# A change to a kernel

A Trainium2 kernel in raw Bass. Each change is traced through the code before it is run; then its result is given, and at the end why.

## The inputs

From the reference program:

~~~python
kernel_name = 'mk_adj_preln_d2_adj_r2_9ce8bd'
~~~

The reference program's inputs, by name, type and shape:

~~~text
x: float32 [2048, 512]
adj: float32 [2048, 2048]
L1_gnn_adj_scaling_factor: float32 []
L1_gnn_weight: float32 [512, 512]
L1_gnn_wgt_alpha: float32 []
L1_gnn_act_alpha: float32 []
L1_gnn_act_alpha2: float32 []
~~~

## The kernel

This version passes the check below. Lines that stand in the diff are not repeated here, as marked.

~~~python
from contextlib import ExitStack
import concourse.bass as bass
from concourse import mybir
ALU = mybir.AluOpType
ACT = mybir.ActivationFunctionType
AX_X = mybir.AxisListType.X
F32 = mybir.dt.float32
F32R = mybir.dt.float32r
BF16 = mybir.dt.bfloat16
P = 128
GROUP = 4
RING = 2
STAGE = 4
LN_EPS = 1e-5
ACT_LEVELS = 15.0
WGT_LEVELS = 7.0
ROUND = 12582912.0
FREE = 1
TINY = 2.0 ** -100
def chain_plans(starts):
    plans = {"act": {}, "dve": {}, "pe": {}}
    for j, s in enumerate(starts):
        for eng, parts in (("dve", ((s, 0), (s + 1, 1), (s + 2, 2), (s + 6, 3))),
                           ("act", ((s, 0), (s + 1, 1), (s + 4, 2), (s + 6, 3))),
                           ("pe", ((s + 2, 2), (s + 4, 3)))):
            for k, part in parts:
                plans[eng].setdefault(k, []).append((j, part))
    return plans
def wait_for(eng, sem, value):
    if isinstance(value, int) and value <= 0:
        return
    eng.wait_ge(sem, value)
def gnn_layers_kernel(
    nc: bass.Bass,
    x: bass.AP,
    adj: bass.AP,
    weight: bass.AP,
    params: bass.AP,
    out: bass.AP,
):
    N, D = x.shape
    NB = N // P
    NG = NB // GROUP
    DC = D // P
    GC = GROUP * P
    STEPS = NG * NB
    assert N % (P * GROUP) == 0 and D == 512 and NB == NG * GROUP and DC == GROUP
    u_dram = nc.dram_tensor("u_scratch", [N, D], F32).ap()
    x1_dram = nc.dram_tensor("x1_scratch", [N, D], F32).ap()
    adj_rows = adj.rearrange("(k p) n -> p k n", p=P)
    x_rows = x.rearrange("(k p) d -> p k d", p=P)
    u_rows = u_dram.rearrange("(k p) d -> p k d", p=P)
    x1_rows = x1_dram.rearrange("(k p) d -> p k d", p=P)
    out_rows = out.rearrange("(k p) d -> p k d", p=P)
    w_rows = weight.rearrange("(c p) n -> p c n", p=P)
    plans = chain_plans([1, 4, 6, 9])
    last_plans = chain_plans([1, 3, 5, 7])
    LINKS_LAYERNORM = 6
    LINKS_CHAINS = 10 * GROUP
    with ExitStack() as ctx:
        def sb(name, shape, dt, where=ctx):
            return where.enter_context(nc.sbuf_tensor(name, shape, dt))
        def pb(name, shape, dt):
            return ctx.enter_context(nc.psum_tensor(name, shape, dt))
        def sem(name):
            return ctx.enter_context(nc.semaphore(name))
        adjT = sb("adjT", [P, NB, N], F32)
# ... lines 68 to 73 stand in the diff
        ipar = sb("ipar", [P, 4], F32)
        delta = sb("delta", [P, 4], F32)
        kappa = sb("kappa", [P, 1], F32)
        dinv = sb("dinv", [P, NB], F32)
        stats = sb("stats", [P, GROUP, 6], F32)
        mv = sb("mv", [P, GROUP, 2], F32)
        var_ = sb("var_", [P, NB], F32)
        root = sb("root", [P, NB], F32)
# ... lines 82 to 113 stand in the diff
        a_loaded = [sem(f"a_loaded{i}") for i in range(STAGE)]
        ident_made = sem("ident_made")
        ident_zeroed = sem("ident_zeroed")
        ones_made = sem("ones_made")
        a_rowsummed = sem("a_rowsummed")
        bank_filled = [sem(f"bank_filled{i}") for i in range(GROUP)]
        bank_drained = [sem(f"bank_drained{i}") for i in range(GROUP)]
        w_stat = sem("w_stat")
        w_total = sem("w_total")
        w_mean = sem("w_mean")
        var_made = sem("var_made")
# ... lines 125 to 130 stand in the diff
        b_loaded = [sem(f"b_loaded{i}") for i in range(STAGE)]
        b_formed = sem("b_formed")
        hi_made = sem("hi_made")
        lo_made = sem("lo_made")
        vhi_made = sem("vhi_made")
        vlo_made = sem("vlo_made")
        steps_done = sem("steps_done")
        acc_ready = sem("acc_ready")
        acc_drained = sem("acc_drained")
        u_made = sem("u_made")
        u_stored = sem("u_stored")
        u_loaded = [sem(f"u_loaded{i}") for i in range(NG)]
        xr_loaded = [sem(f"xr_loaded{i}") for i in range(GROUP)]
        x1_stored = [sem(f"x1_stored{i}") for i in range(GROUP)]
        x1_loaded = [sem(f"x1_loaded{i}") for i in range(GROUP)]
        out_stored = [sem(f"out_stored{i}") for i in range(GROUP)]
        h2_made = sem("h2_made")
        h2q_made = sem("h2q_made")
        h2qT_ready = sem("h2qT_ready")
# ... lines 150 to 168 stand in the diff
                    wait_for(sp, a_rowsummed, piece - STAGE + 1)
# ... lines 170 to 181 stand in the diff
                    wait_for(sp, lo_made, step(0, q, k) - STAGE + 1)
                    sp.dma_start(b_stage[:, k % STAGE, :],
                                 adj_rows[:, k, bass.ds(q * GC, GC)]).then_inc(b_loaded[k % STAGE], 16)
                    if k == 7 and not (isinstance(q, int) and q == 0):
                        store_u(q - 1)
            def store_u(q):
                sp.wait_ge(u_made, GROUP * (q + 1))
                sp.dma_start(u_rows[:, bass.ds(q * GROUP, GROUP), :], rows[:, :, :]).then_inc(u_stored, 16)
            load_b(0)
            with sp.Fori(1, NG) as q:
                load_b(q)
            for g in range(NG - 1):
                sp.wait_ge(vlo_made, step(0, NG - 1, GROUP * (g + 1)))
                sp.wait_ge(vhi_made, step(0, NG - 1, GROUP * (g + 1)))
                if g == 0:
                    sp.wait_ge(u_stored, 16 * (FREE + NG - 1))
                sp.dma_start(vec[:, g * GROUP:(g + 1) * GROUP, :],
                             u_rows[:, g * GROUP:(g + 1) * GROUP, :]).then_inc(u_loaded[g], 16)
            store_u(NG - 1)
            sp.wait_ge(u_stored, 16 * (FREE + NG))
            sp.wait_ge(vlo_made, STEPS)
            sp.wait_ge(vhi_made, STEPS)
            sp.dma_start(vec[:, NB - GROUP:NB, :], u_rows[:, NB - GROUP:NB, :]).then_inc(u_loaded[NG - 1], 16)
            for j in range(GROUP):
                sp.dma_start(rows[:, j, :], x_rows[:, j, :]).then_inc(xr_loaded[j], 16)
            def store_x1(q):
                for j in range(GROUP):
                    sp.wait_ge(acc_drained, GROUP * (NG + q) + j + 1)
                    sp.dma_start(x1_rows[:, bass.ds(q * GROUP + j, 1), :], rows[:, j:j + 1, :]
                                 ).then_inc(x1_stored[j], 16)
            with sp.Fori(1, NG) as q:
                store_x1(q - 1)
                for j in range(GROUP):
                    sp.wait_ge(sq_made, GROUP * (q - 1) + j + 1)
                    sp.dma_start(rows[:, j:j + 1, :], x_rows[:, bass.ds(q * GROUP + j, 1), :]
                                 ).then_inc(xr_loaded[j], 16)
            store_x1(NG - 1)
            for j in range(GROUP):
                sp.wait_ge(sq_made, GROUP * (NG - 1) + j + 1)
                sp.wait_ge(x1_stored[j], 16 * NG)
                sp.dma_start(rows[:, j, :], x1_rows[:, j, :]).then_inc(x1_loaded[j], 16)
            def store_out(q):
                for j in range(GROUP):
                    sp.wait_ge(acc_drained, GROUP * (2 * NG + q) + j + 1)
                    sp.dma_start(out_rows[:, bass.ds(q * GROUP + j, 1), :], rows[:, j:j + 1, :]
                                 ).then_inc(out_stored[j], 16)
            with sp.Fori(1, NG) as q:
                store_out(q - 1)
                for j in range(GROUP):
                    sp.wait_ge(out_stored[j], 16 * q)
                    sp.dma_start(rows[:, j:j + 1, :], x1_rows[:, bass.ds(q * GROUP + j, 1), :]
                                 ).then_inc(x1_loaded[j], 16)
            store_out(NG - 1)
            for j in range(GROUP):
                sp.wait_ge(out_stored[j], 16 * NG)
        @block.gpsimd
        def _(pool):
            nc.gpsimd.memset(ident32[:, :], 0.0).then_inc(ident_zeroed, 1)
            nc.gpsimd.memset(ident16[:, :], 0.0).then_inc(ident_zeroed, 1)
            nc.gpsimd.memset(ones[:, :], 1.0).then_inc(ones_made, 1)
            pool.wait_ge(ident_zeroed, 2)
            for m in (ident32, ident16):
                nc.gpsimd.affine_select(out=m[:, :], in_=m[:, :], compare_op=ALU.not_equal, fill=1.0,
                                        base=0, pattern=[[-1, P]], channel_multiplier=1
                                        ).then_inc(ident_made, 1)
            def split_low(phase, q):
                for k in range(NB):
                    n = step(phase, q, k)
                    pool.wait_ge(vhi_made, n + 1)
                    wait_for(pool, steps_done, n - RING + 1)
                    nc.gpsimd.tensor_tensor(vlo[:, k % RING, :], vec[:, k, :], vhi32[:, k % RING, :],
                                            ALU.subtract).then_inc(vlo_made, 1)
            for phase in range(2):
                split_low(phase, 0)
# ... lines 256 to 262 stand in the diff
        def _(act):
# ... lines 264 to 317 stand in the diff
                    nc.scalar.activation(rows[:, j, :], rows[:, j, :], ACT.Relu, bias=nbias[:, 0:1],
                                         scale=rs[:, 0:1]).then_inc(h2_made, 1)
                elif part == 2:
                    act.wait_ge(h2qT_ready, i + FREE + 1)
                    act.wait_ge(sup_ready, i + FREE)
                    nc.scalar.activation(h2qT[:, :, :], t16[:, 0:D].rearrange("p (c r) -> p c r", c=DC),
                                         ACT.Copy).then_inc(h2qT_made, 1)
                else:
                    act.wait_ge(sup_ready, i + FREE + 1)
                    nc.scalar.activation(rows[:, j, :], sup[:, :], ACT.Relu, scale=delta[:, 2:3]
# ... lines 328 to 334 stand in the diff
            with act.Fori(1, NG) as q:
                group(0, q, {})
            group(1, 0, {})
            with act.Fori(1, NG) as q:
                group(1, q, plans["act"], q - 1)
            group(2, 0, last_plans["act"], NG - 1)
            with act.Fori(1, NG) as q:
                group(2, q, {})
        @block.vector
        def _(dve):
            links = [0, 0]
            rounds = [0]
            def link(ins):
                links[1] += 1
                ins.then_inc(link_sem, 1)
                dve.wait_ge(link_sem, rounds[0] + links[0] + links[1])
            def links_close(times, per=None):
                assert per is None or links[1] == per, links
                links[0] += links[1] * times
                links[1] = 0
                rounds[0] = 0
            def rsqrt(width, requests):
                v, y, a = var_[:, 0:width], rs[:, 0:width], newton[:, 0:width]
                dve.wait_ge(root_made, requests)
                link(nc.vector.reciprocal(y, root[:, 0:width]))
                link(nc.vector.tensor_tensor(a, y, v, ALU.mult))
                link(nc.vector.tensor_tensor(a, a, y, ALU.mult))
                link(nc.vector.tensor_scalar(a, a, -0.5, 1.5, ALU.mult, ALU.add))
                link(nc.vector.tensor_tensor(y, y, a, ALU.mult))
            dve.wait_ge(params_loaded, 16)
            link(nc.vector.reciprocal(ipar[:, :], par[:, :]))
            link(nc.vector.tensor_scalar(delta[:, 0:1], par[:, 2:3], 1.0 / ACT_LEVELS, None, ALU.mult))
            link(nc.vector.tensor_scalar(delta[:, 1:2], par[:, 1:2], 1.0 / WGT_LEVELS, None, ALU.mult))
            link(nc.vector.tensor_tensor(delta[:, 2:3], delta[:, 0:1], delta[:, 1:2], ALU.mult))
# ... lines 369 to 419 stand in the diff
                phase0(rg)
            links_close(NG - 1, LINKS_LAYERNORM)
            for b in range(GROUP):
                dve.wait_ge(bank_drained[b], NG * NG)
            dve.wait_ge(a_rowsummed, NG * NG)
            link(nc.vector.tensor_reduce(out=rowsum[:, :], in_=rowpart[:, :, :].rearrange("p c b -> p b c"),
                                         op=ALU.add, axis=AX_X))
            link(nc.vector.tensor_reduce(out=colsum[:, :], in_=colpart[:, :].rearrange("p (c b) -> p b c", c=NG),
                                         op=ALU.add, axis=AX_X))
# ... lines 429 to 453 stand in the diff
                    dve.wait_ge(acc_ready, (GROUP - 1) * (phase * NG + q) + b + 1)
                else:
                    dve.wait_ge(steps_done, step(phase, q, NB))
            def drain(phase, q):
                for b in range(GROUP):
                    wait_bank(phase, q, b)
                    if phase == 0:
                        if b == 0:
                            dve.wait_ge(u_stored, 16 * (q + FREE))
                        nc.vector.scalar_tensor_tensor(
                            out=rows[:, b:b + 1, :], in0=acc[:, b:b + 1, :], scalar=0.5,
                            in1=vec[:, bass.ds(q * GROUP + b, 1), :],
                            op0=ALU.mult, op1=ALU.add).then_inc(acc_drained, 1)
                    elif phase == 1:
                        dve.wait_ge(xr_loaded[b], 16 * (q + 1))
                        nc.vector.tensor_tensor(rows[:, b, :], rows[:, b, :], acc[:, b, :], ALU.add
                                                ).then_inc(acc_drained, 1)
                    else:
                        dve.wait_ge(x1_loaded[b], 16 * (q + 1))
                        nc.vector.scalar_tensor_tensor(
                            out=rows[:, b, :], in0=acc[:, b, :], scalar=kappa[:, 0:1], in1=rows[:, b, :],
                            op0=ALU.mult, op1=ALU.add).then_inc(acc_drained, 1)
            def scale_u(q):
                for b in range(GROUP):
                    dve.wait_ge(acc_drained, GROUP * q + b + 1)
                    nc.vector.tensor_scalar(rows[:, b, :], rows[:, b, :], dinv[:, bass.ds(q * GROUP + b, 1)],
                                            None, ALU.mult).then_inc(u_made, 1)
            def quantise(tile, inverse, result):
                link(nc.vector.tensor_scalar(tile, tile, inverse, 1.0, ALU.mult, ALU.min))
                link(nc.vector.tensor_scalar(tile, tile, ACT_LEVELS, ROUND, ALU.mult, ALU.add))
                return nc.vector.tensor_scalar(result, tile, -ROUND, None, ALU.add)
            def chain(g, j, part):
                i = g * GROUP + j
                if part == 0:
                    dve.wait_ge(acc_drained, NG * GROUP + i + 1)
                    nc.vector.bn_stats(out=stats[:, 0, :], in_=rows[:, j, :])
                    dve.drain()
                    link(nc.vector.bn_aggr(out=mv[:, 0, :], in_=stats[:, 0, :]))
# ... lines 492 to 498 stand in the diff
                elif part == 2:
                    dve.wait_ge(h2_made, i + 1)
                    dve.wait_ge(h2qT_ready, i + FREE)
                    quantise(rows[:, j, :], ipar[:, 2:3], h2q[:, :]).then_inc(h2q_made, 1)
                else:
                    dve.wait_ge(sup_made, i + FREE + 1)
                    quantise(rows[:, j:j + 1, :], ipar[:, 3:4], sq[:, bass.ds(i, 1), :]
                             ).then_inc(sq_made, 1)
            def group(phase, q, drained, plan, g=None):
                if not isinstance(q, int):
                    rounds[0] = (q - 1) * LINKS_CHAINS
                for k in range(0, NB, 2):
                    if phase == 0:
                        form_b(q, k)
                        form_b(q, k + 1)
                    split_low(phase, q, k)
                    if k == 0 and drained:
                        drain(*drained)
# ... lines 517 to 527 stand in the diff
            links_close(1, 0)
            with dve.Fori(1, NG) as q:
                group(1, q, (1, q - 1), plans["dve"], q - 1)
            links_close(NG - 1, LINKS_CHAINS)
            group(2, 0, (1, NG - 1), last_plans["dve"], NG - 1)
            links_close(1, LINKS_CHAINS)
            with dve.Fori(1, NG) as q:
                group(2, q, (2, q - 1), {})
            drain(2, NG - 1)
        @block.tensor
        def _(pe):
# ... lines 539 to 550 stand in the diff
                    pe.wait_ge(a_loaded[cg], 16 * (rg + 1))
                    for kk in range(GROUP):
                        wait_for(pe, bank_drained[kk], piece)
                        for r in range(GROUP):
                            ins = nc.tensor.transpose(bank[kk][:, r * P:(r + 1) * P],
                                                      a_stage[:, cg, r, kk * P:(kk + 1) * P], ident32[:, :])
                        ins.then_inc(bank_filled[kk], 1)
            phase0(0)
            with pe.Fori(1, NG) as rg:
# ... lines 560 to 584 stand in the diff
                    elif last:
                        ins.then_inc(acc_ready, 1)
            def chain(i, part):
                if part == 2:
                    pe.wait_ge(h2q_made, i + 1)
                    pe.wait_ge(h2qT_made, i + FREE)
                    for c in range(DC):
                        ins = nc.tensor.transpose(t16[:, c * P:(c + 1) * P], h2q[:, c * P:(c + 1) * P],
                                                  ident16[:, :])
                    ins.then_inc(h2qT_ready, 1)
                elif part == 3:
                    pe.wait_ge(h2qT_made, i + FREE + 1)
                    pe.wait_ge(sup_made, i + FREE)
                    for c in range(DC):
                        ins = nc.tensor.matmul(sup[:, :], h2qT[:, c, :], wq[:, c, :],
                                               start=c == 0, stop=c == DC - 1)
                    ins.then_inc(sup_ready, 1)
# ... lines 602 to 613 stand in the diff
            group(2, 0, last_plans["pe"], NG - 1)
            with pe.Fori(1, NG) as q:
                group(2, q, {})
_OUTS = [((2048, 512), "float32")]
def kernel(**inputs):
    import numpy as _np
    import concourse.bacc as _bacc
    from concourse import mybir as _mybir
    from concourse.bass_utils import run_bass_kernel_spmd as _run
    def scalar(name):
        return _np.asarray(inputs[name]).reshape(1, 1)
    params = _np.ascontiguousarray(_np.broadcast_to(_np.concatenate(
        [scalar("L1_gnn_adj_scaling_factor"), scalar("L1_gnn_wgt_alpha"), scalar("L1_gnn_act_alpha"),
         scalar("L1_gnn_act_alpha2")], axis=1), (P, 4)))
    given = {"x": inputs["x"], "adj": inputs["adj"], "weight": inputs["L1_gnn_weight"], "params": params}
    nc = _bacc.Bacc("TRN2", target_bir_lowering=False, num_devices=1)
    arrays, args = {}, []
    for name, a in given.items():
        a = _np.ascontiguousarray(a)
        arrays[f"in_{name}_dram"] = a
        args.append(nc.dram_tensor(f"in_{name}_dram", a.shape, _mybir.dt.from_np(a.dtype), kind="ExternalInput").ap())
    for i, (shape, dtype) in enumerate(_OUTS):
        dt = _mybir.dt.from_np(_np.dtype(dtype))
        args.append(nc.dram_tensor(f"out_{i}_dram", shape, dt, kind="ExternalOutput").ap())
    gnn_layers_kernel(nc, *args)
    r = _run(nc, [arrays], core_ids=[0])
    return r.results[0]["out_0_dram"]
~~~

## The check

Each version is built for the chip and then run in the instruction-level simulator with its race detector on. The run must end, and the outputs must be finite and agree with the reference within bounds. A version can fail by a data race, a semaphore race, a deadlock, NaN or inf, wrong values, a read of memory that it has not written, or a refusal by the build. The simulator fills memory that was never written with NaN and refuses most reads of bytes that still belong to an earlier tile.

## Change 1, to the kernel above

~~~diff
--- before.py
+++ after.py
@@ -68,6 +68,8 @@
         with ExitStack() as left:
             vec = sb("vec", [P, NB, D], F32, left)
         sq_wide = sb("sq_wide", [P, NB, D], F32R)
+        with ExitStack() as before_wq:
+            ones = sb("ones", [P, P], F32, before_wq)
         wq = sb("wq", [P, DC, D], BF16)
         ident16 = sb("ident16", [P, P], BF16)
         par = sb("par", [P, 4], F32)
@@ -82,32 +84,40 @@
         rs = sb("rs", [P, NB], F32)
         newton = sb("newton", [P, NB], F32)
         nbias = sb("nbias", [P, GROUP], F32)
+        wst = sb("wst", [P, 2 * DC + 2], F32)
+        rowpart = sb("rowpart", [P, NG, NB], F32)
+        colpart = sb("colpart", [P, NG * NB], F32)
+        rowsum = sb("rowsum", [P, NB], F32)
+        colsum = sb("colsum", [P, NB], F32)
+        deg = sb("deg", [P, NB], F32)
         with ExitStack() as early:
             a_stage = sb("a_stage", [P, STAGE, GROUP, GC], F32, early)
-            w_sb = sb("w_sb", [P, DC, D], F32, early)
             ident32 = sb("ident32", [P, P], F32, early)
-            ones = sb("ones", [P, P], F32, early)
-            rowpart = sb("rowpart", [P, NG, NB], F32, early)
-            colpart = sb("colpart", [P, NG * NB], F32, early)
-            rowsum = sb("rowsum", [P, NB], F32, early)
-            colsum = sb("colsum", [P, NB], F32, early)
-            deg = sb("deg", [P, NB], F32, early)
-            wst = sb("wst", [P, 8], F32, early)
-        hi = sb("hi", [P, RING, GC], F32R)
-        lo = sb("lo", [P, RING, GC], F32R)
-        vhi = sb("vhi", [P, RING, D], F32R)
-        vlo = sb("vlo", [P, RING, D], F32R)
+        halves = sb("halves", [P, 4 * RING, D], F32R)
+        hi, lo, vhi, vlo = (halves[:, i * RING:(i + 1) * RING, :] for i in range(4))
+        hi_wide, lo_wide = (halves[:, i * 2 * RING:(i + 1) * 2 * RING, :] for i in range(2))
         rows = sb("rows", [P, GROUP, D], F32)
         h2q = sb("h2q", [P, D], BF16)
         h2qT = sb("h2qT", [P, DC, P], BF16)
         with ExitStack() as first:
             b_stage = sb("b_stage", [P, STAGE, GC], F32, first)
+            w_sb = sb("w_sb", [P, DC, D], F32, first)
         sq = sb("sq", [P, NB, D], BF16)
         acc = pb("acc", [P, GROUP, D], F32)
         bank = [pb(f"bank{i}", [P, GC], F32) for i in range(GROUP)]
         sup = bank[0]
         t16 = bank[1][:, :].bitcast(BF16)
-        hi32, vhi32 = hi[:].bitcast(F32), vhi[:].bitcast(F32)
+        vhi32 = vhi.bitcast(F32)
+        def step(phase, q, k):
+            return phase * STEPS + q * NB + k
+        def slots(phase, q, k):
+            n = step(phase, q, k)
+            if phase < 2:
+                return hi[:, k % RING, :], lo[:, k % RING, :], n - RING + 1
+            free = n - 2 * RING + 1
+            if isinstance(q, int):
+                free = max(free, min(n - RING + 1, 2 * STEPS))
+            return hi_wide[:, k % (2 * RING), :], lo_wide[:, k % (2 * RING), :], free
         params_loaded = sem("params_loaded")
         w_loaded = sem("w_loaded")
         x_loaded = sem("x_loaded")
@@ -125,6 +135,7 @@
         root_made = sem("root_made")
         norm_made = sem("norm_made")
         h_made = sem("h_made")
+        dinv_made = sem("dinv_made")
         g_made = sem("g_made")
         wq_made = sem("wq_made")
         link_sem = sem("link_sem")
@@ -150,19 +161,15 @@
         h2qT_made = sem("h2qT_made")
         sup_ready = sem("sup_ready")
         sup_made = sem("sup_made")
+        sq_widened_act = sem("sq_widened_act")
         sq_widened = sem("sq_widened")
         sq_made = sem("sq_made")
-        def step(phase, q, k):
-            return phase * STEPS + q * NB + k
+        root_degree, root_weights, root_block = NG + 1, NG + 2, NG + 3
         block = ctx.enter_context(nc.Block())
         @block.sync
         def _(sp):
             sp.sem_inc(u_stored, FREE * 16)
             def load_adj(rg):
-                if not isinstance(rg, int):
-                    sp.wait_ge(x_loaded, 16 * rg)
-                sp.dma_start(vec[:, bass.ds(rg * GROUP, GROUP), :],
-                             x_rows[:, bass.ds(rg * GROUP, GROUP), :]).then_inc(x_loaded, 16)
                 for cg in range(NG):
                     piece = rg * NG + cg
                     wait_for(sp, bank_filled[GROUP - 1], piece - STAGE + 1)
@@ -170,12 +177,16 @@
                     sp.dma_start(a_stage[:, cg, :, :],
                                  adj_rows[:, bass.ds(rg * GROUP, GROUP), cg * GC:(cg + 1) * GC]
                                  ).then_inc(a_loaded[cg], 16)
+                if not isinstance(rg, int):
+                    sp.wait_ge(x_loaded, 16 * rg)
+                sp.dma_start(vec[:, bass.ds(rg * GROUP, GROUP), :],
+                             x_rows[:, bass.ds(rg * GROUP, GROUP), :]).then_inc(x_loaded, 16)
             load_adj(0)
             with sp.Fori(1, NG) as rg:
                 load_adj(rg)
+            sp.dma_start(w_sb[:, :, :], w_rows).then_inc(w_loaded, 16)
             sp.wait_ge(bank_filled[GROUP - 1], NG * NG)
             sp.wait_ge(a_rowsummed, NG * NG)
-            sp.wait_ge(wq_made, 1)
             def load_b(q):
                 for k in range(NB):
                     wait_for(sp, hi_made, step(0, q, k) - STAGE + 1)
@@ -256,7 +267,7 @@
                 with pool.Fori(1, NG) as q:
                     split_low(phase, q)
             pool.wait_ge(vhi_made, 2 * STEPS)
-            for k in range(NB):
+            for k in range(NB // 2, NB):
                 pool.wait_ge(sq_made, k + 1)
                 nc.gpsimd.tensor_copy(sq_wide[:, k, :], sq[:, k, :]).then_inc(sq_widened, 1)
         @block.scalar
@@ -264,54 +275,71 @@
             act.sem_inc(h2qT_made, FREE)
             act.sem_inc(sup_made, FREE)
             act.dma_start(par[:, :], params[:, :]).then_inc(params_loaded, 16)
-            act.dma_start(w_sb[:, :, :], w_rows).then_inc(w_loaded, 16)
-            act.wait_ge(w_loaded, 16)
-            nc.scalar.activation(acc[:, :, :], w_sb[:, :, :], ACT.Copy, accum_out=wst[:, 0:1]
-                                 ).then_inc(w_stat, 1)
-            act.wait_ge(w_mean, 1)
-            nc.scalar.activation(acc[:, :, :], w_sb[:, :, :], ACT.Square, bias=wst[:, 2:3],
-                                 accum_out=wst[:, 1:2]).then_inc(w_stat, 1)
             def take_root(count, width):
                 act.wait_ge(var_made, count)
                 nc.scalar.activation(root[:, 0:width], var_[:, 0:width], ACT.Sqrt).then_inc(root_made, 1)
-            take_root(1, 1)
             def phase0(rg):
-                take_root(rg + 2, GROUP)
+                for cg in range(NG):
+                    for kk in range(GROUP):
+                        kb = cg * GROUP + kk
+                        act.wait_ge(bank_filled[kk], rg * NG + cg + 1)
+                        nc.scalar.activation(adjT[:, kb, bass.ds(rg * GC, GC)], bank[kk][:, :], ACT.Copy,
+                                             accum_out=colpart[:, bass.ds(rg * NB + kb, 1)]
+                                             ).then_inc(bank_drained[kk], 1)
+                take_root(rg + 1, GROUP)
                 act.wait_ge(norm_made, rg + 1)
                 for j in range(GROUP):
                     tile = vec[:, bass.ds(rg * GROUP + j, 1), :]
                     nc.scalar.activation(tile, tile, ACT.Relu, bias=nbias[:, j:j + 1],
                                          scale=rs[:, j:j + 1]).then_inc(h_made, 1)
-                for cg in range(NG):
-                    for kk in (0, 2):
-                        kb = cg * GROUP + kk
-                        act.wait_ge(bank_filled[kk], rg * NG + cg + 1)
-                        nc.scalar.activation(adjT[:, kb, bass.ds(rg * GC, GC)], bank[kk][:, :], ACT.Copy,
-                                             accum_out=colpart[:, bass.ds(rg * NB + kb, 1)]
-                                             ).then_inc(bank_drained[kk], 1)
             phase0(0)
             with act.Fori(1, NG) as rg:
                 phase0(rg)
-            take_root(NG + 2, NB)
+            take_root(root_degree, NB)
+            act.wait_ge(dinv_made, 1)
             def split_high(phase, q, k):
                 n = step(phase, q, k)
-                wait_for(act, steps_done, n - RING + 1)
+                hi_slot, _, free = slots(phase, q, k)
+                static = isinstance(q, int)
+                if phase == 0 and static:
+                    nc.scalar.activation(vec[:, k, :], vec[:, k, :], ACT.Copy, scale=dinv[:, k:k + 1]
+                                         ).then_inc(g_made, 1)
+                wait_for(act, steps_done, free)
+                if phase < 2:
+                    if phase == 0 and static:
+                        act.wait_ge(g_made, k + 1)
+                    if phase == 1 and static and k % GROUP == 0:
+                        act.wait_ge(u_loaded[k // GROUP], 16)
+                    nc.scalar.activation(vhi[:, k % RING, :], vec[:, k, :], ACT.Copy).then_inc(vhi_made, 1)
                 if phase == 0:
                     act.wait_ge(b_formed, n + 1)
                     piece = b_stage[:, k % STAGE, :]
                 else:
                     piece = adjT[:, k, bass.ds(q * GC, GC)]
-                nc.scalar.activation(hi[:, k % RING, :], piece, ACT.Copy).then_inc(hi_made, 1)
-                if phase < 2:
-                    if phase == 0 and isinstance(q, int):
-                        act.wait_ge(g_made, k + 1)
-                    if phase == 1 and isinstance(q, int) and k % GROUP == 0:
-                        act.wait_ge(u_loaded[k // GROUP], 16)
-                    nc.scalar.activation(vhi[:, k % RING, :], vec[:, k, :], ACT.Copy).then_inc(vhi_made, 1)
+                nc.scalar.activation(hi_slot, piece, ACT.Copy).then_inc(hi_made, 1)
+            def weight_sums(k):
+                if 2 <= k < 2 + DC:
+                    if k == 2:
+                        act.wait_ge(w_loaded, 16)
+                    nc.scalar.activation(bank[3][:, :], w_sb[:, k - 2, :], ACT.Copy,
+                                         accum_out=wst[:, k - 2:k - 1]).then_inc(w_stat, 1)
+                elif 8 <= k < 8 + DC:
+                    if k == 8:
+                        act.wait_ge(w_mean, 1)
+                    nc.scalar.activation(bank[3][:, :], w_sb[:, k - 8, :], ACT.Square,
+                                         bias=wst[:, 2 * DC:2 * DC + 1],
+                                         accum_out=wst[:, DC + k - 8:DC + k - 7]).then_inc(w_stat, 1)
+                elif k == 13:
+                    take_root(root_weights, 1)
+            def widen(k):
+                if k == 0:
+                    act.wait_ge(vlo_made, 2 * STEPS)
+                act.wait_ge(sq_made, k + 1)
+                nc.scalar.activation(sq_wide[:, k, :], sq[:, k, :], ACT.Copy).then_inc(sq_widened_act, 1)
             def chain(g, j, part):
                 i = g * GROUP + j
                 if part == 0:
-                    take_root(NG + 3 + i, 1)
+                    take_root(root_block + i, 1)
                 elif part == 1:
                     act.wait_ge(norm_made, NG + 1 + i)
                     act.wait_ge(x1_stored[j], 16 * (g + 1))
@@ -328,7 +356,11 @@
                                          ).then_inc(sup_made, 1)
             def group(phase, q, plan, g=None):
                 for k in range(NB):
+                    if phase == 2 and isinstance(q, int) and k < NB // 2:
+                        widen(k)
                     split_high(phase, q, k)
+                    if phase == 0 and isinstance(q, int):
+                        weight_sums(k)
                     for j, part in plan.get(k, ()):
                         chain(g, j, part)
             group(0, 0, {})
@@ -369,51 +401,30 @@
             link(nc.vector.tensor_scalar(delta[:, 3:4], par[:, 3:4], 1.0 / ACT_LEVELS, None, ALU.mult))
             link(nc.vector.tensor_tensor(kappa[:, :], par[:, 0:1], ipar[:, 0:1], ALU.mult))
             link(nc.vector.tensor_tensor(kappa[:, :], kappa[:, :], delta[:, 3:4], ALU.mult))
-            dve.wait_ge(w_total, 1)
-            nc.vector.tensor_scalar(wst[:, 2:3], bank[0][:, 0:1], -1.0 / (D * D), None, ALU.mult
-                                    ).then_inc(w_mean, 1)
-            dve.wait_ge(w_total, 2)
-            nc.vector.tensor_scalar(var_[:, 0:1], bank[0][:, 1:2], 1.0 / (D * D - 1), None, ALU.mult
-                                    ).then_inc(var_made, 1)
-            dve.wait_ge(var_made, 1)
-            rsqrt(1, 1)
-            wf = w_sb[:, :, :]
-            link(nc.vector.tensor_scalar(wf, wf, wst[:, 2:3], rs[:, 0:1], ALU.add, ALU.mult))
-            link(nc.vector.tensor_scalar(wf, wf, ipar[:, 1:2], 1.0, ALU.mult, ALU.min))
-            link(nc.vector.tensor_scalar(wf, wf, -1.0, WGT_LEVELS, ALU.max, ALU.mult))
-            nc.vector.tensor_scalar(wq[:, :, :], wf, ROUND, -ROUND, ALU.add, ALU.add).then_inc(wq_made, 1)
             links_close(1)
             def phase0(rg):
+                for cg in range(NG):
+                    dve.wait_ge(a_loaded[cg], 16 * (rg + 1))
+                    nc.vector.tensor_reduce(out=rowpart[:, cg, bass.ds(rg * GROUP, GROUP)],
+                                            in_=a_stage[:, cg, :, :], op=ALU.add, axis=AX_X
+                                            ).then_inc(a_rowsummed, 1)
                 dve.wait_ge(x_loaded, 16 * (rg + 1))
                 if not isinstance(rg, int):
                     rounds[0] = (rg - 1) * LINKS_LAYERNORM
                     dve.wait_ge(h_made, GROUP * rg)
                 for j in range(GROUP):
-                    ins = nc.vector.bn_stats(out=stats[:, j, :], in_=vec[:, bass.ds(rg * GROUP + j, 1), :]
-                                             .rearrange("p a d -> p (a d)"))
+                    nc.vector.bn_stats(out=stats[:, j, :], in_=vec[:, bass.ds(rg * GROUP + j, 1), :]
+                                       .rearrange("p a d -> p (a d)"))
                 dve.drain()
                 for j in range(GROUP):
                     ins = nc.vector.bn_aggr(out=mv[:, j, :], in_=stats[:, j, :])
                 link(ins)
                 nc.vector.tensor_scalar(var_[:, 0:GROUP], mv[:, :, 1], LN_EPS, None, ALU.add
                                         ).then_inc(var_made, 1)
-                rsqrt(GROUP, rg + 2)
+                rsqrt(GROUP, rg + 1)
                 nc.vector.scalar_tensor_tensor(out=nbias[:, :], in0=mv[:, :, 0], scalar=-1.0,
                                                in1=rs[:, 0:GROUP],
                                                op0=ALU.mult, op1=ALU.mult).then_inc(norm_made, 1)
-                for cg in range(NG):
-                    piece = rg * NG + cg
-                    dve.wait_ge(a_loaded[cg], 16 * (rg + 1))
-                    nc.vector.tensor_reduce(out=rowpart[:, cg, bass.ds(rg * GROUP, GROUP)],
-                                            in_=a_stage[:, cg, :, :], op=ALU.add, axis=AX_X
-                                            ).then_inc(a_rowsummed, 1)
-                    for kk in (1, 3):
-                        kb = cg * GROUP + kk
-                        dve.wait_ge(bank_filled[kk], piece + 1)
-                        nc.vector.tensor_scalar(adjT[:, kb, bass.ds(rg * GC, GC)], bank[kk][:, :], 1.0, None,
-                                                ALU.mult, ALU.add,
-                                                accum_out=colpart[:, bass.ds(rg * NB + kb, 1)]
-                                                ).then_inc(bank_drained[kk], 1)
             phase0(0)
             links_close(1, LINKS_LAYERNORM)
             with dve.Fori(1, NG) as rg:
@@ -429,25 +440,40 @@
             link(nc.vector.tensor_tensor(deg[:, :], rowsum[:, :], colsum[:, :], ALU.add))
             link(nc.vector.tensor_scalar(deg[:, :], deg[:, :], 0.5, 1.0, ALU.mult, ALU.add))
             nc.vector.tensor_scalar(var_[:, :], deg[:, :], TINY, None, ALU.max).then_inc(var_made, 1)
-            dve.wait_ge(var_made, NG + 2)
-            rsqrt(NB, NG + 2)
-            link(nc.vector.scalar_tensor_tensor(out=dinv[:, :], in0=deg[:, :], scalar=0.0, in1=rs[:, :],
-                                                op0=ALU.is_gt, op1=ALU.mult))
-            dve.wait_ge(h_made, NB)
-            for k in range(NB):
-                nc.vector.tensor_scalar(vec[:, k, :], vec[:, k, :], dinv[:, k:k + 1], None, ALU.mult
-                                        ).then_inc(g_made, 1)
+            rsqrt(NB, root_degree)
+            nc.vector.scalar_tensor_tensor(out=dinv[:, :], in0=deg[:, :], scalar=0.0, in1=rs[:, :],
+                                           op0=ALU.is_gt, op1=ALU.mult).then_inc(dinv_made, 1)
             links_close(1)
+            def weights(k):
+                mean, total, wf = wst[:, 2 * DC:2 * DC + 1], wst[:, 2 * DC + 1:2 * DC + 2], w_sb[:, :, :]
+                if k == 7:
+                    dve.wait_ge(w_total, 1)
+                    link(nc.vector.tensor_reduce(out=total, in_=bank[0][:, 0:DC], op=ALU.add, axis=AX_X))
+                    nc.vector.tensor_scalar(mean, total, -1.0 / (D * D), None, ALU.mult
+                                            ).then_inc(w_mean, 1)
+                elif k == 13:
+                    dve.wait_ge(w_total, 2)
+                    link(nc.vector.tensor_reduce(out=total, in_=bank[0][:, DC:2 * DC], op=ALU.add, axis=AX_X))
+                    nc.vector.tensor_scalar(var_[:, 0:1], total, 1.0 / (D * D - 1), None, ALU.mult
+                                            ).then_inc(var_made, 1)
+                elif k == 14:
+                    rsqrt(1, root_weights)
+                    link(nc.vector.tensor_scalar(wf, wf, mean, rs[:, 0:1], ALU.add, ALU.mult))
+                    link(nc.vector.tensor_scalar(wf, wf, ipar[:, 1:2], 1.0, ALU.mult, ALU.min))
+                elif k == 15:
+                    link(nc.vector.tensor_scalar(wf, wf, -1.0, WGT_LEVELS, ALU.max, ALU.mult))
+                    nc.vector.tensor_scalar(wq[:, :, :], wf, ROUND, -ROUND, ALU.add, ALU.add
+                                            ).then_inc(wq_made, 1)
             def form_b(q, k):
                 dve.wait_ge(b_loaded[k % STAGE], 16 * (q * (NB // STAGE) + k // STAGE + 1))
                 nc.vector.tensor_tensor(b_stage[:, k % STAGE, :], b_stage[:, k % STAGE, :],
                                         adjT[:, k, bass.ds(q * GC, GC)], ALU.add).then_inc(b_formed, 1)
             def split_low(phase, q, k):
-                n = step(phase, q, k)
+                hi_slot, lo_slot, free = slots(phase, q, k)
                 piece = b_stage[:, k % STAGE, :] if phase == 0 else adjT[:, k, bass.ds(q * GC, GC)]
-                dve.wait_ge(hi_made, n + 1)
-                wait_for(dve, steps_done, n - RING + 1)
-                nc.vector.tensor_tensor(lo[:, k % RING, :], piece, hi32[:, k % RING, :], ALU.subtract
+                dve.wait_ge(hi_made, step(phase, q, k) + 1)
+                wait_for(dve, steps_done, free)
+                nc.vector.tensor_tensor(lo_slot, piece, hi_slot.bitcast(F32), ALU.subtract
                                         ).then_inc(lo_made, 1)
             def wait_bank(phase, q, b):
                 if b < GROUP - 1:
@@ -492,7 +518,7 @@
                     nc.vector.tensor_scalar(var_[:, 0:1], mv[:, 0, 1:2], LN_EPS, None, ALU.add
                                             ).then_inc(var_made, 1)
                 elif part == 1:
-                    rsqrt(1, NG + 3 + i)
+                    rsqrt(1, root_block + i)
                     nc.vector.scalar_tensor_tensor(out=nbias[:, 0:1], in0=mv[:, 0, 0:1], scalar=-1.0,
                                                    in1=rs[:, 0:1], op0=ALU.mult, op1=ALU.mult
                                                    ).then_inc(norm_made, 1)
@@ -517,11 +543,15 @@
                     for j, part in plan.get(k, ()):
                         chain(g, j, part)
                     split_low(phase, q, k + 1)
+                    if phase == 0 and isinstance(q, int):
+                        weights(k)
+                        weights(k + 1)
                     if k == 0 and drained and drained[0] == 0:
                         scale_u(drained[1])
                     for j, part in plan.get(k + 1, ()):
                         chain(g, j, part)
             group(0, 0, None, {})
+            links_close(1)
             with dve.Fori(1, NG) as q:
                 group(0, q, (0, q - 1), {})
             group(1, 0, (0, NG - 1), {})
@@ -539,12 +569,7 @@
             pe.sem_inc(h2qT_ready, FREE)
             pe.sem_inc(sup_ready, FREE)
             pe.wait_ge(ones_made, 1)
-            for s in range(2):
-                pe.wait_ge(w_stat, s + 1)
-                nc.tensor.matmul(bank[0][:, s:s + 1], ones[:, :], wst[:, s:s + 1], start=True, stop=True
-                                 ).then_inc(w_total, 1)
             pe.wait_ge(ident_made, 2)
-            pe.wait_ge(var_made, 1)
             def phase0(rg):
                 for cg in range(NG):
                     piece = rg * NG + cg
@@ -560,25 +585,28 @@
                 phase0(rg)
             def mm_step(phase, q, k):
                 n = step(phase, q, k)
-                s = k % RING
+                hi_slot, lo_slot, _ = slots(phase, q, k)
                 pe.wait_ge(hi_made, n + 1)
                 if phase < 2:
                     pe.wait_ge(vhi_made, n + 1)
                     pe.wait_ge(vlo_made, n + 1)
-                    moving = vhi[:, s, :]
+                    moving = vhi[:, k % RING, :]
                 else:
                     if isinstance(q, int):
-                        pe.wait_ge(sq_widened, k + 1)
+                        if k < NB // 2:
+                            pe.wait_ge(sq_widened_act, k + 1)
+                        else:
+                            pe.wait_ge(sq_widened, k - NB // 2 + 1)
                     moving = sq_wide[:, k, :]
                 pe.wait_ge(lo_made, n + 1)
                 first, last = k == 0, k == NB - 1
                 for b in range(GROUP):
-                    hi_b, lo_b = hi[:, s, b * P:(b + 1) * P], lo[:, s, b * P:(b + 1) * P]
+                    hi_b, lo_b = hi_slot[:, b * P:(b + 1) * P], lo_slot[:, b * P:(b + 1) * P]
                     if first:
                         wait_for(pe, acc_drained, GROUP * (phase * NG + q - 1) + b + 1)
                     nc.tensor.matmul(acc[:, b, :], hi_b, moving, start=first, stop=False)
                     if phase < 2:
-                        nc.tensor.matmul(acc[:, b, :], hi_b, vlo[:, s, :], start=False, stop=False)
+                        nc.tensor.matmul(acc[:, b, :], hi_b, vlo[:, k % RING, :], start=False, stop=False)
                     ins = nc.tensor.matmul(acc[:, b, :], lo_b, moving, start=False, stop=last)
                     if b == GROUP - 1:
                         ins.then_inc(steps_done, 1)
@@ -602,12 +630,19 @@
             def group(phase, q, plan, g=None):
                 for k in range(NB):
                     mm_step(phase, q, k)
+                    if phase == 0 and isinstance(q, int) and k in (5, 11):
+                        total_weights(1 + k // 6)
                     for j, part in plan.get(k, ()):
                         chain(g * GROUP + j, part)
-            pe.wait_ge(wq_made, 1)
+            def total_weights(count):
+                cols = slice((count - 1) * DC, count * DC)
+                pe.wait_ge(w_stat, count * DC)
+                nc.tensor.matmul(bank[0][:, cols], ones[:, :], wst[:, cols], start=True, stop=True
+                                 ).then_inc(w_total, 1)
             group(0, 0, {})
             with pe.Fori(1, NG) as q:
                 group(0, q, {})
+            pe.wait_ge(wq_made, 1)
             group(1, 0, {})
             with pe.Fori(1, NG) as q:
                 group(1, q, plans["pe"], q - 1)
~~~

### Trace

**1. Inventory in diff order.**
- `ones` moves to a freed slot ahead of `wq`. `wst`, `rowpart`, `colpart`, `rowsum`, `colsum` and `deg` leave `early`; `wst` has 10 columns.
- `halves` replaces hi/lo/vhi/vlo, `w_sb` joins `first`, and `slots()` gives phase 2 a four-deep ring.
- New semaphores are `dinv_made` and `sq_widened_act`; root counts are renumbered.
- SP loads adj before x, then loads `w_sb`, and drops its `wq_made` wait.
- Pool widens blocks 8..15 only.
- - ACT drains all banks, scales vec by dinv, sums the weights into `wst` with `bank[3]` as scratch, and widens blocks 0..7.
- DVE drops its drains, the vec scaling and the early weight work; `weights(k)` runs inside group(0,0).
- PE calls `total_weights` at k = 5 and 11 and waits `wq_made` before phase 1.

**2. Space, bytes per partition.** adjT 131072, vec/sq_wide 32768, wq 4096, ident16 256: 168192. par, ipar, delta 48, kappa 4, dinv 64, stats 96, mv 32, var_/root/rs/newton 256, nbias 16: 516. wst 40, rowpart 256, colpart 256, three of 64: 744. The tail is halves 16384 + rows 8192 + h2q 1024 + h2qT 1024 + max(b_stage 8192 + w_sb 8192, sq 16384) = 43008, above `early` at 33280. The total is 212460. The Trainium skill's SBUF page gives about 208 KiB usable, 212992. The margin is a few hundred bytes; padding each tensor to 32 bytes adds 116 and to 64 adds 340. It fits.

**3. Overlays in the tail.** a_stage covers 0..32768 and ident32 up to 33280. b_stage covers 26624..34816, w_sb 34816..43008. Does the early `w_sb` load, issued with no wait, hit a_stage or ident32? 34816 > 33280, so no. b_stage slot 3 covers ident32, but `sp.wait_ge(bank_filled[GROUP - 1], NG * NG)` means the last transposes are complete, and `a_rowsummed` 16 covers DVE's reads. halves is first written after `act.wait_ge(dinv_made, 1)`, which DVE reaches only after bank_drained and a_rowsummed reach 16. sq overwrites w_sb only in chain part 3, after sup_made, behind PE's `wq_made` wait.

**4. `ones` under `wq`.** Pool writes ones and PE waits `ones_made`. The last read is total_weights(2). DVE writes wq at k=15, after `dve.wait_ge(w_total, 2)` at k=13. Ordered.

**5. Phase 0 counts.** SP's piece 7 needs bank_filled[3] >= 4 and a_rowsummed >= 4, all from rg=0, and x(1) follows it; no cycle. PE's transpose waits bank_drained[kk] >= piece, now incremented by ACT alone, 16 per bank. ACT drains 16 banks, then `take_root(rg + 1, GROUP)`; DVE reaches var_made rg+1 from a_loaded and x_loaded without needing ACT beyond h_made 4·rg. var_made runs 1..4, then 5 = root_degree, 6 = root_weights, 7+i = root_block+i. LINKS_LAYERNORM stays 1+5 = 6.

**6. Removed `dve.wait_ge(h_made, NB)`.** Does DVE overwrite rs while ACT's Relu reads it? rsqrt waits root_made 5, and that Sqrt follows the Relus on ACT, whose queue the Trainium skill's PSUM page calls strict FIFO. DVE no longer scales vec. ACT's in-place scaling follows dinv_made, which depends on that same root_made 5. The removed `var_made` wait is covered by the root_made wait in rsqrt.

**7. Vec scaling and the order of vhi and hi.** At k=0 ACT scales vec[0], increments g_made to 1, waits g_made 1, writes vhi, then hi. Dynamic q uses the already scaled vec. In phase 1 vhi at k=12 waits u_loaded[3], which needs scale_u(3). DVE reaches that after split_low of k=0 and 1, whose hi pieces ACT has issued after u_loaded[0] only. u_loaded[0] needs store_u(2), issued inside load_b(3). No cycle.

**8. Weight work in group(0,0).** ACT sums at k=2..5, so w_stat reaches 4. PE waits 4 after step 5 and writes bank[0] columns 0..3. DVE's k=6 iteration needs hi 7, which ACT issues before blocking at k=8 on w_mean; weights(7) then waits w_total 1 and increments w_mean. ACT squares at k=8..11, w_stat 8; PE writes columns 4..7 after step 11. weights(13) needs split_low(13), hence hi_made 14; ACT issues that before `take_root(6, 1)`. DVE's k=14 pass needs hi 14 and 15, issued once var_made is 6; its rsqrt waits root_made 6. No deadlock.

**9. PSUM banks in that work.** PE's second write to bank[0] follows w_stat 8, hence w_mean, hence DVE's linked reduce of columns 0..3. DVE reads columns 4..7 after w_total 2. sup shares bank[0], but its matmuls follow `pe.wait_ge(wq_made, 1)`. bank[3] takes only ACT's scratch after its last drain; its four-byte fp32 writes are legal. The second `start=True` clears bits, not data, and no other group is open in that bank.

**10. Weight operands.** `wst[:, 8:9]` holds -mean; Square uses it as bias and DVE as the add scalar. The four column totals are reduced to one, divided by D² and D²-1. The mean's later DVE read lies behind w_total 2, which depends on w_mean. The extra links are folded by `links_close(1)` after group(0,0), so the later `links_close(1, 0)` still sees 0.

**11. Ring switch, risky place.** In phase 2, n=128: free = max(125, min(127, 128)) = 127. hi_wide[0] is old hi slot 0 and lo_wide[0] is old vhi slot 0, both last used by step 126, which 127 covers. n=129: 128, all of phase 1 done. n=130 writes old lo slot 0, n=131 old lo slot 1, both with 128. n=132: 129, so step 128 is done. At q=3, k=15, n=191: 188, so step 187, the same slot, is done. Pool's reads of vhi are covered because PE waited vlo_made for each step, and DVE's reads of hi because PE waited lo_made.

**12. Widening.** ACT writes sq_wide over vec[0..7] after `act.wait_ge(vlo_made, 2 * STEPS)`, so Pool's reads are done, and so are ACT's own vhi reads, since Pool waited vhi_made for each step. sq_made 8 exists already, since chains 0..11 run in phase 1. PE waits sq_widened_act k+1 up to 8, then sq_widened 1..8 for k=8..15. Step 12 needs sq_made 13, from DVE's k=7 chain; step 15 needs DVE's k=13, which requires steps only through 9. Both are reachable.

**13. Forecast.** No fault stands. The riskiest new access is lo_wide over the old vhi/vlo slots, closed by `free = max(free, min(n - RING + 1, 2 * STEPS))`; the margin of a few hundred bytes remains the other residual risk. The version is expected to pass.

Verdict before the run: it passes the check (chance of passing: 87 in 100).

### Result

The version passed the check.

## Why change 1 passed

A near version failed with a data race:

~~~text
RaceCondition: Single-core race (core 0)
WRITE(b_stage) without proper synchronization with prior op WRITE(colpart) which is Activation instruction #77, but this WRITE is only synchronized with Activation instructions through #76. The current op is SDMA packets on HWDGE queue of SP (qSPDynamicHW) engines 0,1,2,3,4,5,6,7,8,9,10,11,12,13,14,15 (#24 on engine 0).
Prior Instruction I-1094 : ACT Activation out=[dt.float32@adjT_set:R[Activation_tmp_1086][[32768, 128], [1, 512]], dt.float32@colpart_set:R[Activation_tmp_1092][[64, 128], [1, 1]]] in=[dt.float32@bank0_set:[[512, 128], [1, 512]], 0, 1, 0] func=ActivationFunctionType.Copy  update:S[bank_drained0]++1
[cut]
~~~

From that version to this one:

~~~diff
--- before.py
+++ after.py
@@ -69,4 +69,6 @@
             vec = sb("vec", [P, NB, D], F32, left)
         sq_wide = sb("sq_wide", [P, NB, D], F32R)
+        with ExitStack() as before_wq:
+            ones = sb("ones", [P, P], F32, before_wq)
         wq = sb("wq", [P, DC, D], BF16)
         ident16 = sb("ident16", [P, P], BF16)
@@ -83,14 +85,13 @@
         newton = sb("newton", [P, NB], F32)
         nbias = sb("nbias", [P, GROUP], F32)
-        ones = sb("ones", [P, P], F32)
         wst = sb("wst", [P, 2 * DC + 2], F32)
+        rowpart = sb("rowpart", [P, NG, NB], F32)
+        colpart = sb("colpart", [P, NG * NB], F32)
+        rowsum = sb("rowsum", [P, NB], F32)
+        colsum = sb("colsum", [P, NB], F32)
+        deg = sb("deg", [P, NB], F32)
         with ExitStack() as early:
             a_stage = sb("a_stage", [P, STAGE, GROUP, GC], F32, early)
             ident32 = sb("ident32", [P, P], F32, early)
-            rowpart = sb("rowpart", [P, NG, NB], F32, early)
-            colpart = sb("colpart", [P, NG * NB], F32, early)
-            rowsum = sb("rowsum", [P, NB], F32, early)
-            colsum = sb("colsum", [P, NB], F32, early)
-            deg = sb("deg", [P, NB], F32, early)
         halves = sb("halves", [P, 4 * RING, D], F32R)
         hi, lo, vhi, vlo = (halves[:, i * RING:(i + 1) * RING, :] for i in range(4))
~~~

The place most easily broken is the reuse of the `early` bytes by `b_stage`. By the printed shapes, counted from the start of `early`, `b_stage` covers 26624..34816 and its slot 3 starts at 32768, just past `a_stage`.

In the near version `colpart` followed `ident32` and `rowpart`, at 33536..33792, inside slot 3. SP's first load of that slot waits only `sp.wait_ge(bank_filled[GROUP - 1], NG * NG)` and `sp.wait_ge(a_rowsummed, NG * NG)`. Those cover PE's transposes and DVE's row sums. The last piece's ACT drains increment `bank_drained`, which SP does not wait on. The message names that pair: `WRITE(b_stage)` against `WRITE(colpart)` by Activation #77, which reads bank0; likely its last drain.

Now `colpart = sb("colpart", [P, NG * NB], F32)` stands before `early`, so only `a_stage` and `ident32` remain beneath the load, and the two waits cover both. The kernel before change 1 kept `colpart` in `early` too, but `w_sb` lay ahead of it, pushing it past 34816.

The rule comes from the message and code: an overlay needs each earlier accessor covered, here by SP's waits, directly or through another engine's wait. That moving `ones` under `wq` is what pays for the space is likely.

The trace in hindsight. The forecast was right. Step 3 decided it: it lays out the tail, ends `early` at 33280 and shows the two SP waits cover what is left there. It did not say that `colpart` would have been unprotected in slot 3, and step 13 ranked the `lo_wide` ring as riskiest instead.

One false step. Step 12: "which requires steps only through 9". PE's part 3 for the chain starting at 7 stands at k = 11, so `sup_ready` for block 15 needs steps through 11. Step 15 still comes later, so no cycle arises.

The pass settles, for the build and simulator, that the layout of step 2 fits and that the ring switch of step 11 is ordered. It settles nothing about the chip.

To carry over. When scoped buffers are removed or reordered so that later ones slide down onto a DMA target, recompute the offsets and check that the DMA's waits cover every engine that still writes or reads each overlaid buffer, not only the largest one.
